# A change to a kernel

A Trainium2 kernel in raw Bass. Each change is traced through the code before it is run; then its result is given, and at the end why.

## The inputs

From the reference program:

~~~python
kernel_name = 'mk_recurrent_d1_jaxref_r8_1e2448'
~~~

The reference program's inputs, by name, type and shape:

~~~text
L0_attn_hidden_states: float32 [2, 512, 512]
L0_attn_in_proj_w: float32 [18560, 512]
L0_attn_conv_w: float32 [10240, 1, 4]
L0_attn_conv_b: float32 [10240]
L0_attn_dt_bias: float32 [128]
L0_attn_D: float32 [128]
L0_attn_norm_w: float32 [8192]
L0_attn_out_proj_w: float32 [512, 8192]
L0_ffn_w1: int32 [5504, 64]
L0_ffn_s1: float32 [11008]
L0_ffn_w2: int32 [5504, 64]
L0_ffn_s2: float32 [11008]
L0_ffn_w3: int32 [5504, 64]
L0_ffn_s3: float32 [11008]
~~~

## The kernel

This version passes the check below. Parts that the changes do not touch are left out, as marked.

~~~python
from contextlib import ExitStack
import concourse.bass as bass
from concourse import mybir
ALU = mybir.AluOpType
ACT = mybir.ActivationFunctionType
F32 = mybir.dt.float32
R32 = mybir.dt.float32r
I32 = mybir.dt.int32
P = 128
SEQS, SEQ, DIM = 2, 512, 512
KT = DIM // P
HEADS, HD = 128, 64
GROUPS, CHUNK = 8, 128
INTER = HEADS * HD
GCH = INTER // GROUPS
HALF = GCH // 2
GH = HEADS // GROUPS
NC = SEQ // CHUNK
TT = SEQS * SEQ // P
CONVS = GCH // P + 2
TILES = GCH // P
BODIES = SEQS * GROUPS
NQ = 4
Q_DT, Q_DEC, Q_CS, Q_CD = range(NQ)
EPS = 1e-5
DT_MIN, DT_MAX = 0.001, 100.0
HIDDEN = 1376
MT = HIDDEN // P
MREST = HIDDEN - MT * P
SH = 4
Q_BUFS = (2, 1, 1)
LN_TILES = [(0, 2), (2, 4), (4, 8)]
X_POS = [0, 2, 4, 5, 6, 7, 8, 9]
BC_POS = [1, 3]
class Body:
    def __init__(self, n, seq, group):
        self.n, self.seq, self.group = n, seq, group
    def plus(self, d):
        m = self.seq + d
        if m == self.seq:
            return self
        return Body(self.n + d, m % SEQS, self.group + m // SEQS if m // SEQS else self.group)
    def exists(self):
        return not isinstance(self.n, int) or 0 <= self.n < BODIES
    def is_number(self, n):
        return isinstance(self.n, int) and self.n == n
def at(body, k, d):
    k += d
    return body.plus(k // TILES), k % TILES
def wait(eng, sem, count):
    if isinstance(count, int) and count <= 0:
        return
    eng.wait_ge(sem, count)
FILL, DRAIN = Body(-1, 1, -1), Body(BODIES, 0, GROUPS)
def over_bodies(eng, step, ahead=None, drain=None):
    for n in range(BODIES):
        for k in range(TILES):
            step(Body(n, n % SEQS, n // SEQS), k)
            if n == BODIES - 1 and ahead:
                ahead(k)
    for k in range(3):
        if drain:
            drain(k)
        step(DRAIN, k)
def group_exists(group):
    return not isinstance(group, int) or 0 <= group < GROUPS
def gate_piece(body, k):
    if body.seq == 1 and k >= 2:
        group, pos = body.group + 1, k - 2
    elif body.seq == 0 and k < 2:
        group, pos = body.group, k + 6
    else:
        return []
    return [(group, pos)] if group_exists(group) else []
def out_piece(body, k):
    return [(body.group, k)] if body.seq == 0 and body.exists() else []
def bc_piece(body, k):
    nx = body.plus(1)
    return [(nx, k // 2 - 1)] if k in (2, 4) and nx.exists() else []
def split_mm(pe, dst, terms):
    for i, (a_hi, a_lo, b_hi, b_lo) in enumerate(terms):
        pe.matmul(dst, a_hi, b_hi, start=(i == 0), stop=False)
        pe.matmul(dst, a_hi, b_lo, start=False, stop=False)
        mm = pe.matmul(dst, a_lo, b_hi, start=False, stop=(i == len(terms) - 1))
    return mm
def by_head(ap):
    return ap.rearrange("p (c j d) -> p c j d", j=2, d=HD)
def per_token(hp, q, k, chunks):
    return (hp[:, q, k, :].rearrange("p (j c) -> p c j", j=2)[:, 0:chunks, :].unsqueeze(3)
            .broadcast_to((P, chunks, 2, HD)))
def build(nc, x, w_conv, w_gate, w_out, w_dt, conv_p, norm_p, head_p, consts, w1q, w1s, w3q, w3s,
          w2q, w2s, shifts, out):
    x_t = x.rearrange("b (t p) d -> (b t) p d", p=P)
    out_t = out.rearrange("b (t p) d -> (b t) p d", p=P)
    cs_d = nc.dram_tensor("cs_d", (SEQS, HEADS, SEQ), F32).ap()
    e_d = nc.dram_tensor("e_d", (SEQS, HEADS, SEQ), F32).ap()
    hp_d = nc.dram_tensor("hp_d", (SEQS, P, NQ, GROUPS, TILES, 2 * NC), F32).ap()
    mamba_d = nc.dram_tensor("mamba_d", (TT, P, DIM), F32).ap()
    with ExitStack() as ctx:
        def sem(name):
            return ctx.enter_context(nc.semaphore(name))
        def alloc(stack, name, shape, dt=F32):
            return stack.enter_context(nc.sbuf_tensor(name, [P] + shape, dt))
        sh = alloc(ctx, "sh", [2, SH], I32)
        rstd = alloc(ctx, "rstd", [NC])
        rstd_sum = alloc(ctx, "rstd_sum", [NC])
        neg_half = alloc(ctx, "neg_half", [8])
        one = alloc(ctx, "one", [1])
        nw_all = alloc(ctx, "nw_all", [GROUPS, TILES])
        dc_all = alloc(ctx, "dc_all", [GROUPS, TILES])
        cw_all = alloc(ctx, "cw_all", [GROUPS, CONVS, 5])
        alloc(ctx, "to_line", [40])
        ident = alloc(ctx, "ident", [P])
        mask = alloc(ctx, "mask", [P])
        xn_hi = alloc(ctx, "xn_hi", [KT, SEQS * SEQ], R32)
        xn_lo = alloc(ctx, "xn_lo", [KT, SEQS * SEQ], R32)
        main = ExitStack()
        conv_hi = [alloc(main, f"conv_hi{i}", [KT, P], R32) for i in range(3)]
        conv_lo = [alloc(main, f"conv_lo{i}", [KT, P], R32) for i in range(3)]
        raw_x = alloc(main, "raw_x", [2, DIM])
        raw_b = alloc(main, "raw_b", [DIM])
        raw_g = alloc(main, "raw_g", [DIM])
        raw_o = alloc(main, "raw_o", [DIM])
        z = alloc(main, "z", [3, SEQ])
        b_t = alloc(main, "b_t", [SEQ])
        gate_hi = [alloc(main, f"gate_hi{h}", [KT, HALF], R32) for h in range(2)]
        gate_lo = [alloc(main, f"gate_lo{h}", [KT, HALF], R32) for h in range(2)]
        c_t = alloc(main, "c_t", [2, SEQ])
        xt = alloc(main, "xt", [4, SEQ])
        gm = alloc(main, "gm", [NC, CHUNK])
        b_tok = alloc(main, "b_tok", [NC, P])
        gate = alloc(main, "gate", [4, SEQ])
        lm = [alloc(main, f"lm{i}", [2 * NC, CHUNK]) for i in range(3)]
        hp = [alloc(main, f"hp{h}", [NQ, TILES, 2 * NC]) for h in range(2)]
        pre = ExitStack()
        x_in = alloc(pre, "x_in", [TT, DIM])
        stage = alloc(pre, "stage", [NQ, GROUPS, TILES, 2 * NC])
        wdt_raw = alloc(pre, "wdt_raw", [KT, P])
        wdt_hi = alloc(pre, "wdt_hi", [KT, P], R32)
        qt = [alloc(pre, f"qt{q}", [TT, CHUNK]) for q in range(NQ)]
        ecs = alloc(pre, "ecs", [TT, CHUNK])
        soft = alloc(pre, "soft", [TT, CHUNK])
        wdt_lo = alloc(pre, "wdt_lo", [KT, P], R32)
        heads = alloc(pre, "heads", [3])
        d_row = alloc(pre, "d_row", [P])
        pick = alloc(pre, "pick", [2, P // 2])
        bn = alloc(pre, "bn", [TT, 6])
        mv = alloc(pre, "mv", [TT, 2])
        ln_r = alloc(pre, "ln_r", [TT])
        ones = alloc(pre, "ones", [CHUNK])
        pre.close()
        wout_hi, wout_lo = [], []
        for h in range(2):
            wout_hi.append(alloc(main, f"wout_hi{h}", [4, DIM], R32))
            wout_lo.append(alloc(main, f"wout_lo{h}", [4, DIM], R32))
            if h == 0:
                acc = alloc(main, "acc", [TT, DIM])
        sq = alloc(main, "sq", [SEQ])
        sq_sum = alloc(main, "sq_sum", [SEQ])
        y_hi = alloc(main, "y_hi", [2, SEQ], R32)
        y_lo = alloc(main, "y_lo", [2, SEQ], R32)
        yt = alloc(main, "yt", [2, SEQ])
        ec = [alloc(main, f"ec{i}", [(NC - 1) * CHUNK]) for i in range(2)]
        xdt = alloc(main, "xdt", [NC * P])
        xw = alloc(main, "xw", [(NC - 1) * P])
        state = alloc(main, "state", [NC - 1, P])
        main.close()
        q_raw = [[alloc(ctx, f"q_raw{i}{k}", [DIM], I32) for k in range(Q_BUFS[i])] for i in range(3)]
        q_s = [[alloc(ctx, f"q_s{i}{k}", [DIM]) for k in range(Q_BUFS[i])] for i in range(3)]
        up_hi = [[alloc(ctx, f"up_hi{i}{k}", [KT, P], R32) for k in range(2)] for i in range(2)]
        up_lo = [[alloc(ctx, f"up_lo{i}{k}", [KT, P], R32) for k in range(2)] for i in range(2)]
        w2_hi = alloc(ctx, "w2_hi", [MT + 1, DIM], R32)
        w2_lo = alloc(ctx, "w2_lo", [MT + 1, DIM], R32)
        h_hi = alloc(ctx, "h_hi", [MT + 1, SEQS * SEQ], R32)
        h_lo = alloc(ctx, "h_lo", [MT + 1, SEQS * SEQ], R32)
        fa = alloc(ctx, "fa", [2, DIM])
        fh = alloc(ctx, "fh", [2, DIM])
        bank = [ctx.enter_context(nc.psum_tensor(f"bank{i}", [P, 512], F32)) for i in range(8)]
        ps_a, ps_g, ps_x, ps_y = bank[0:4]
        ps_o = bank[4:8]
        qt_bank = bank[4:8]
        x_in_s = [sem(f"x_in_s{i}") for i in range(TT)]
        ident_in = sem("ident_in")
        small_in = sem("small_in")
        wdt_in = sem("wdt_in")
        bn_done = sem("bn_done")
        lnr_done = sem("lnr_done")
        xn_done = sem("xn_done")
        xnt_done = sem("xnt_done")
        xnhi_done = sem("xnhi_done")
        xnlo_done = sem("xnlo_done")
        wdt_s = sem("wdt_s")
        wdtlo_s = sem("wdtlo_s")
        dtp_done = sem("dtp_done")
        pick_done = sem("pick_done")
        dmm_done = sem("dmm_done")
        dc_done = sem("dc_done")
        pa = sem("pa")
        pd = sem("pd")
        dt_done, wg_done = sem("dt_done"), sem("wg_done")
        qt_tr = sem("qt_tr")
        qt_ev = sem("qt_ev")
        cs_out = [sem(f"cs_out{b}") for b in range(SEQS)]
        e_out = [sem(f"e_out{b}") for b in range(SEQS)]
        hp0_ev = sem("hp0_ev")
        hp_out = sem("hp_out")
        init_p = sem("init_p")
        rawx_in = [sem(f"rawx_in{i}") for i in range(2)]
        rawb_in = sem("rawb_in")
        rawg_in = sem("rawg_in")
        gate0_in = [sem(f"gate0_in{i}") for i in range(4)]
        rawo_in = sem("rawo_in")
        hp_in = [sem(f"hp_in{i}") for i in range(2)]
        row_in = [sem(f"row_in{i}") for i in range(3)]
        ec_in = [sem(f"ec_in{i}") for i in range(2)]
        whi_x, whi_b, whi_g, whi_o = sem("whi_x"), sem("whi_b"), sem("whi_g"), sem("whi_o")
        ws_o = sem("ws_o")
        wlo_x, wlo_b, wlo_g, wlo_o = sem("wlo_x"), sem("wlo_b"), sem("wlo_g"), sem("wlo_o")
        xp_done, bp_done = sem("xp_done"), sem("bp_done")
        tap0_x, tap0_b = sem("tap0_x"), sem("tap0_b")
        taps_x, taps_b = sem("taps_x"), sem("taps_b")
        xs_done, bs_done = sem("xs_done"), sem("bs_done")
        gate_done = sem("gate_done")
        gev_done = sem("gev_done")
        gs_done = sem("gs_done")
        gm_mm, gm_done = sem("gm_mm"), sem("gm_done")
        bt_mm, bt_done = sem("bt_mm"), sem("bt_done")
        ss_mm, rs_done, rv_done = sem("ss_mm"), sem("rs_done"), sem("rv_done")
        tx_done = sem("tx_done")
        xdt_done, xw_done = sem("xdt_done"), sem("xw_done")
        min_done, exp_done, sc_done = sem("min_done"), sem("exp_done"), sem("sc_done")
        yd_done, yo_done = sem("yd_done"), sem("yo_done")
        st_mm, st0_done, st1_done, st_done = sem("st_mm"), sem("st0_done"), sem("st1_done"), sem("st_done")
        y1_done, t0_done, add_done, yg_done = sem("y1_done"), sem("t0_done"), sem("add_done"), sem("yg_done")
        hi_done, lo_done, sq_done, sqa_done = sem("hi_done"), sem("lo_done"), sem("sq_done"), sem("sqa_done")
        o_done = sem("o_done")
        zero_done = sem("zero_done")
        acc_done = sem("acc_done")
        mamba_out = sem("mamba_out")
        q_in = [[sem(f"q_in{i}{k}") for k in range(Q_BUFS[i])] for i in range(3)]
        sh_in = sem("sh_in")
        nib_done = [sem(f"nib_done{i}") for i in range(3)]
        val_done = [sem(f"val_done{i}") for i in range(3)]
        fhi_done = [sem(f"fhi_done{i}") for i in range(3)]
        flo_done = [sem(f"flo_done{i}") for i in range(3)]
        up_done = sem("up_done")
        fs_done = sem("fs_done")
        fm_done = sem("fm_done")
        hhi_done = sem("hhi_done")
        hlo_done = sem("hlo_done")
        dn_done = sem("dn_done")
        g_done = sem("g_done")
        r1_done = sem("r1_done")
        r2_done = sem("r2_done")
        s_in = [sem(f"s_in{i}") for i in range(2)]
        o_out = [sem(f"o_out{i}") for i in range(2)]
        def sums(body):
            return ps_x if body.is_number(BODIES - 1) else ps_g
        half = [slice(NC * b, NC * (b + 1)) for b in range(SEQS)]
        def token_steps(eng, b):
            eng.wait_ge(pa, (N_SOFT + N_EXPS) * b + N_SOFT)
            eng.wait_ge(pd, N_PD * b + 1)
            eng.tensor_tensor(qt[Q_DT][:, half[b], :], qt[Q_DT][:, half[b], :], ecs[:, half[b], :],
                              ALU.add).then_inc(dt_done, 1)
            eng.wait_ge(dt_done, 3 * b + 1)
            eng.tensor_scalar(qt[Q_DT][:, half[b], :], qt[Q_DT][:, half[b], :], DT_MIN, DT_MAX, ALU.max,
                              ALU.min).then_inc(dt_done, 1)
            eng.wait_ge(dt_done, 3 * b + 2)
            eng.tensor_scalar(qt[Q_CD][:, half[b], :], qt[Q_DT][:, half[b], :], heads[:, 2:3], None,
                              ALU.mult).then_inc(dt_done, 1)
        block = ctx.enter_context(nc.Block())
        N_SOFT = 3
        N_EXPS = NC + 1
        N_PD = 1 + NC
        def gate_raw_tile(group, pos):
            return [raw_g[:, :], raw_o[:, :], gate[:, 2, :], gate[:, 3, :]][pos] if group == 0 and pos < 4 else raw_g[:, :]
        def wait_gate_piece(eng, group, pos):
            if group == 0 and pos < 4:
                eng.wait_ge(gate0_in[pos], 16)
            else:
                eng.wait_ge(rawg_in, 16 * (8 * group + pos - 3))
        def z_bc(body, i):
            return xt[:, 3, :] if body.n == 0 and i == 1 else z[:, 2, :]
        def gate_bank(body, k):
            return ps_g if body.exists() else (ps_y if k == 6 else ps_x)
        def wait_hp(eng, body):
            if body.n == 0:
                eng.wait_ge(hp0_ev, NQ)
            else:
                eng.wait_ge(hp_in[body.seq], 16 * (body.group + body.seq))
        def store_out(sp, t):
            sp.wait_ge(r2_done, t + 1)
            h = col_parts(t)[0]
            sp.dma_start(out_t[t][:, h], fh[:, t % 2, h]).then_inc(o_out[t % 2], 16)
        @block.sync
        def _(sp):
            for t in range(NC):
                sp.dma_start(x_in[:, t, :], x_t[t]).then_inc(x_in_s[t], 16)
            def load_hp(body):
                wait(sp, st_done, TILES * (body.n - 1))
                sp.dma_start(hp[body.seq][:, :, :, :], hp_d[body.seq, :, :, body.group]).then_inc(hp_in[body.seq], 16)
            def load_rows(body, k):
                bd, kr = at(body, k, 3)
                if bd.exists():
                    m = TILES * bd.n + kr
                    if bd.n < SEQS and kr == 0:
                        sp.wait_ge(cs_out[bd.n], 16)
                    wait(sp, yd_done, m - 2)
                    sp.dma_start(lm[m % 3][:, :, :].rearrange("p (j c) l -> p j (c l)", j=2),
                                 cs_d[bd.seq, GH * bd.group + 2 * kr:GH * bd.group + 2 * kr + 2, :]
                                 .partition_broadcast(P)).then_inc(row_in[m % 3], 16)
            def step(body, k):
                for bd, i in bc_piece(body, k + 1):
                    wait(sp, wlo_b, 2 * bd.n + i)
                    sp.dma_start(raw_b[:, :], w_conv[bd.group, BC_POS[i]]).then_inc(rawb_in, 16)
                bx, kx = at(body, k, 5)
                if bx.exists():
                    if kx > 0:
                        wait(sp, wlo_x, TILES * bx.n + kx - 1)
                    sp.dma_start(raw_x[:, kx % 2, :], w_conv[bx.group, X_POS[kx]]).then_inc(rawx_in[kx % 2], 16)
                nx = body.plus(1)
                if k == 3 and nx.exists() and body.n > 0:
                    load_hp(nx)
                load_rows(body, k)
                bd, ke = at(body, k, 1)
                if bd.exists():
                    if bd.n < SEQS and ke == 0:
                        sp.wait_ge(e_out[bd.n], 16)
                    wait(sp, add_done, TILES * bd.n + ke - 1)
                    for j in range(2):
                        sp.dma_start(ec[ke % 2][HD * j:HD * j + HD, :],
                                     e_d[bd.seq, GH * bd.group + 2 * ke + j, CHUNK:SEQ].partition_broadcast(HD)
                                     ).then_inc(ec_in[ke % 2], 16)
                bd, k1 = at(body, k, 1)
                for group, pos in out_piece(bd, k1):
                    wait(sp, wlo_o, TILES * group + pos)
                    if group == 0 and pos == 0:
                        sp.wait_ge(wlo_g, 2)
                    sp.dma_start(raw_o[:, :], w_out[group, pos]).then_inc(rawo_in, 16)
                for group, pos in gate_piece(bd, k1):
                    wait(sp, wlo_g, 8 * group + pos)
                    sp.dma_start(raw_g[:, :], w_gate[group, pos]).then_inc(rawg_in, 16)
                if k == 4 and body.is_number(0):
                    sp.wait_ge(hp_out, 16 * SEQS)
                    load_hp(nx)
                if k == 4 and body.is_number(BODIES - 1):
                    sp.wait_ge(acc_done, NC * (BODIES - 1))
                    sp.dma_start(mamba_d[0:NC].rearrange("t p d -> p t d"), acc[:, 0:NC, :]).then_inc(mamba_out, 16)
            def load_x(kx):
                wait(sp, wlo_x, kx - 1)
                sp.dma_start(raw_x[:, kx % 2, :], w_conv[0, X_POS[kx]]).then_inc(rawx_in[kx % 2], 16)
            def load_gate(pos):
                if pos < 4:
                    sp.dma_start(gate_raw_tile(0, pos), w_gate[0, pos]).then_inc(gate0_in[pos], 16)
                else:
                    sp.wait_ge(wlo_g, 1 if pos == 4 else pos)
                    sp.dma_start(raw_g[:, :], w_gate[0, pos]).then_inc(rawg_in, 16)
            sp.dma_start(wdt_raw[:, :, :], w_dt).then_inc(wdt_in, 16)
            sp.dma_start(raw_b[:, :], w_conv[0, BC_POS[0]]).then_inc(rawb_in, 16)
            load_gate(0)
            load_x(0)
# ... lines 362 to 376 left out
            def load_up(m, k, m_rows, parts=(0, 1)):
                for i in parts:
                    wq, ws = ((w1q, w1s), (w3q, w3s))[i]
                    kb = k % Q_BUFS[i]
                    wait(sp, flo_done[i], m + 1 - Q_BUFS[i])
                    v = [up_cols(t, m_rows) for t in (q_raw[i][kb], q_s[i][kb])]
                    sp.dma_start(v[0], wq[:, :, bass.ds(m * P, m_rows)]).then_inc(q_in[i][kb], 16)
                    sp.dma_start(v[1], ws[:, :, bass.ds(m * P, m_rows)]).then_inc(q_in[i][kb], 16)
            def load_down(m, m_rows):
                wait(sp, flo_done[2], m)
                sp.dma_start(q_raw[2][0][0:m_rows, :], w2q[bass.ds(m * P, m_rows), :]).then_inc(q_in[2][0], 16)
                sp.dma_start(q_s[2][0][0:m_rows, :], w2s[bass.ds(m * P, m_rows), :]).then_inc(q_in[2][0], 16)
            def ahead(s):
                if s == 4:
                    sp.wait_ge(xp_done, TILES * BODIES)
                    load_up(0, 0, P)
                if s == 5:
                    load_up(1, 1, P, (0,))
                    load_down(0, P)
                if s == 7:
                    load_up(1, 1, P, (1,))
# ... lines 398 to 401 left out
            def load_q(m, k, rows):
                load_up(m, k, rows)
                load_down(m - 1, P)
# ... lines 405 to 420 left out
        def _(pe):
            def fp32_chunks(dst, lhs, rhs, chunks):
                for c in chunks:
                    mm = pe.matmul(dst[:, c * P:(c + 1) * P], lhs(c), rhs(c), start=True, stop=True)
                return mm
            def project_bc(bd, i):
                pe.wait_ge(wlo_b, 2 * bd.n + i + 1)
                t = slice(bd.seq * SEQ, (bd.seq + 1) * SEQ)
                split_mm(pe, ps_g[:, :], [
                    (conv_hi[2][:, q, :], conv_lo[2][:, q, :], xn_hi[:, q, t], xn_lo[:, q, t])
                    for q in range(KT)]).then_inc(bp_done, 1)
            def y_off(body, k):
                n = TILES * body.n + k
                pv, kp = at(body, k, -1)
                if pv.exists():
                    pe.wait_ge(st_done, n)
                    pe.wait_ge(y1_done, n)
                    fp32_chunks(ps_y, lambda c: state[:, c - 1, :], lambda c: c_t[:, pv.seq, c * P:(c + 1) * P],
                                range(1, NC)).then_inc(yo_done, 1)
            def conv(body, k):
                bd, kx = at(body, k, 3)
                if bd.exists():
                    m = TILES * bd.n + kx
                    pe.wait_ge(wlo_x, m + 1)
                    wait(pe, taps_x, 3 * m)
                    t = slice(bd.seq * SEQ, (bd.seq + 1) * SEQ)
                    split_mm(pe, ps_a[:, :], [
                        (conv_hi[kx % 2][:, q, :], conv_lo[kx % 2][:, q, :], xn_hi[:, q, t], xn_lo[:, q, t])
                        for q in range(KT)]).then_inc(xp_done, 1)
            def y_diag(body, k):
# ... lines 451 to 469 left out
            def gate_mm(body, k):
                nx = body.plus(1)
                bd, kg = at(body, k, 2)
                if bd.exists():
# ... lines 474 to 486 left out
                    split_mm(pe, gate_bank(body, k)[:, :], [
                        (gate_hi[kg // 4][:, q, o], gate_lo[kg // 4][:, q, o], xn_hi[:, q, t], xn_lo[:, q, t])
                        for q in range(KT)]).then_inc(gate_done, 1)
            def out_mm(body, k):
# ... lines 491 to 552 left out
            def turn_x(body, k):
                n = TILES * body.n + k
                bd, k1 = at(body, k, 1)
                if bd.exists():
                    pe.wait_ge(xs_done, TILES * bd.n + k1 + 1)
                    wait(pe, st_done, n + 1)
                    for c in range(NC):
                        mm = pe.transpose(ps_x[:, c * P:(c + 1) * P], xt[:, k1 % 4, c * P:(c + 1) * P], ident[:, :])
                    mm.then_inc(tx_done, 1)
# ... lines 562 to 592 left out
            def turn(t):
                pe.wait_ge(xn_done, t + 1)
                wait(pe, xnlo_done, t - 3)
                for k in range(KT):
                    mm = pe.transpose(bank[4 + t % 4][:, k * P:(k + 1) * P], x_in[:, t, k * P:(k + 1) * P], ident[:, :])
                mm.then_inc(xnt_done, 1)
            def steps_dt(b, dst):
                t = slice(b * SEQ, (b + 1) * SEQ)
                pe.wait_ge(xnhi_done, NC * (b + 1))
                for w in (wdt_hi, wdt_lo):
                    for k in range(KT):
                        pe.matmul(dst[:, :], w[:, k, :], xn_hi[:, k, t], start=(w is wdt_hi and k == 0), stop=False)
                pe.wait_ge(xnlo_done, NC * (b + 1))
                for k in range(KT):
                    mm = pe.matmul(dst[:, :], wdt_hi[:, k, :], xn_lo[:, k, t], start=False, stop=(k == KT - 1))
                mm.then_inc(dtp_done, 1)
            def turn_q(b):
                for q in range(NQ):
                    for c in range(NC):
                        mm = pe.transpose(qt_bank[q][:, c * P:(c + 1) * P], qt[q][:, NC * b + c, :], ident[:, :])
                    mm.then_inc(qt_tr, 1)
            def second_values():
                pe.wait_ge(wg_done, 4)
                pe.wait_ge(qt_ev, NQ)
                turn_q(1)
# ... lines 618 to 650 left out
            def up(m, k, rows, b, i, last=1):
                t = slice(b * SEQ, (b + 1) * SEQ)
                pe.wait_ge(flo_done[i], m + 1)
                wait(pe, fm_done, 2 * m - 2 + b)
                mm = split_mm(pe, bank[4 * k + 2 * b + i][0:rows, :], [
                    (up_hi[i][k][:, kk, 0:rows], up_lo[i][k][:, kk, 0:rows], xn_hi[:, kk, t], xn_lo[:, kk, t])
                    for kk in range(KT)])
                if i == last:
                    mm.then_inc(up_done, 1)
# ... lines 660 to 663 left out
            def tile(m, k, rows):
                for b in range(SEQS):
                    for i in range(2):
                        up(m, k, rows, b, i)
# ... lines 668 to 686 left out
        def _(act):
            def round_x(body, k):
                bd, kx = at(body, k, 4)
                if bd.exists():
                    m = TILES * bd.n + kx
                    act.wait_ge(rawx_in[kx % 2], 16 * (TILES // 2 * bd.n + kx // 2 + 1))
                    wait(act, xp_done, m - 1)
                    act.activation(conv_hi[kx % 2][:, :, :], raw_x[:, kx % 2, :].rearrange("p (k j) -> p k j", k=KT),
                                   ACT.Copy).then_inc(whi_x, 1)
            def raw_bc(body, k):
                nx = body.plus(1)
                if k in (4, 5) and nx.exists():
                    i = k - 4
                    act.wait_ge(bp_done, 2 * nx.n + i + 1)
                    if not nx.is_number(0):
                        wait(act, bs_done, 2 * nx.n + i)
                    pos = BC_POS[i]
                    act.activation(z_bc(nx, i), ps_g[:, :], ACT.Identity, scale=cw_all[:, nx.group, pos, 3:4],
                                   bias=cw_all[:, nx.group, pos, 4:5]).then_inc(tap0_b, 1)
            def round_bc(body, k):
                for bd, i in bc_piece(body, k):
                    act.wait_ge(rawb_in, 16 * (2 * bd.n + i + 1))
                    wait(act, bp_done, 2 * bd.n + i)
                    act.activation(conv_hi[2][:, :, :], raw_b[:, :].rearrange("p (k j) -> p k j", k=KT),
                                   ACT.Copy).then_inc(whi_b, 1)
            def round_gate(body, k):
                for group, pos in gate_piece(body, k):
                    wait_gate_piece(act, group, pos)
                    wait(act, gate_done, 2 * TILES * (group - 1) + TILES + (4 if pos < 4 else 8))
                    act.activation(gate_hi[pos // 4][:, pos % 4, :], raw_g[:, :], ACT.Copy).then_inc(whi_g, 1)
            def round_out(body, k):
                for group, pos in out_piece(body, k):
# ... lines 719 to 733 left out
            def weights(body, k):
                round_x(body, k)
                raw_bc(body, k)
                round_bc(body, k)
                round_gate(body, k)
                round_out(body, k)
            def work_a(body, k):
                bd, k1 = at(body, k, 1)
                if bd.exists():
                    m = TILES * bd.n + k1
                    if k1 == 0:
                        wait_hp(act, bd)
                    act.wait_ge(min_done, m + 1)
                    for u in range(2 * NC):
                        e = act.activation(lm[m % 3][:, u, :], lm[m % 3][:, u, :], ACT.Exp,
                                           bias=hp[bd.seq][:, Q_CS, k1, u:u + 1])
                    e.then_inc(exp_done, 1)
            def silu_gate(bd, kg):
                m = TILES * bd.n + kg
                act.wait_ge(gev_done, m + 1)
                act.activation(gate[:, kg % 4, :], gate[:, kg % 4, :], ACT.Silu).then_inc(gs_done, 1)
            def silu_x(bd, kx):
                m = TILES * bd.n + kx
                act.wait_ge(taps_x, 3 * m + 3)
                wait(act, y1_done, m - 3)
                act.activation(xt[:, kx % 4, :], z[:, kx % 2, :], ACT.Silu).then_inc(xs_done, 1)
            def gate_raw(body, k):
                bd, kg = at(body, k, 2)
                if bd.exists():
                    m = TILES * bd.n + kg
                    act.wait_ge(gate_done, m + 1)
                    wait(act, yg_done, m - 3)
                    act.activation(gate[:, kg % 4, :], gate_bank(body, k)[:, :], ACT.Copy).then_inc(gev_done, 1)
            def silu_bc(nx, i):
                act.wait_ge(taps_b, 3 * (2 * nx.n + i) + 3)
                if i == 0:
                    wait(act, bt_mm, nx.n)
                else:
                    wait(act, yo_done, TILES * (nx.n - 1))
                act.activation(b_t[:, :] if i == 0 else c_t[:, nx.seq, :], z_bc(nx, i), ACT.Silu
                               ).then_inc(bs_done, 1)
            def raw_x_conv(body, k):
                bd, kx = at(body, k, 3)
                if bd.exists():
                    m = TILES * bd.n + kx
                    pos = X_POS[kx]
                    act.wait_ge(xp_done, m + 1)
                    wait(act, xs_done, m - 1)
                    act.activation(z[:, kx % 2, :], ps_a[:, :], ACT.Identity, scale=cw_all[:, bd.group, pos, 3:4],
                                   bias=cw_all[:, bd.group, pos, 4:5]).then_inc(tap0_x, 1)
            def silus(body, k):
                nx = body.plus(1)
                for d in range(2):
                    bd, kg = at(body, k, d)
                    if bd.exists():
                        silu_gate(bd, kg)
                bd, kx = at(body, k, 2)
                if bd.exists():
                    silu_x(bd, kx)
                if k in (4, 6) and nx.exists():
                    silu_bc(nx, k // 2 - 2)
            def late_silu(body, k):
                bd, kx = at(body, k, 3)
                if bd.exists():
                    silu_x(bd, kx)
            def work_b(body, k):
                raw_x_conv(body, k)
                rest(body, k)
# ... lines 802 to 822 left out
            def step(body, k):
                work_a(body, k)
                weights(body, k)
                work_b(body, k)
            def round_xn(b):
                for t in range(NC * b, NC * b + NC):
                    act.wait_ge(xnt_done, t + 1)
                    act.activation(xn_hi[:, :, t * P:(t + 1) * P],
                                   bank[4 + t % 4][:, :].rearrange("p (k j) -> p k j", k=KT), ACT.Copy
                                   ).then_inc(xnhi_done, 1)
            def softplus(b, src):
                soft_exp(b, src)
                soft_ln(b)
            def soft_exp(b, src):
                n_pa = (N_SOFT + N_EXPS) * b
                if b == 0:
                    act.wait_ge(small_in, 16 * 4)
                act.wait_ge(dtp_done, b + 1)
                act.activation(qt[Q_DEC][:, half[b], :].rearrange("p c l -> p (c l)"), src[:, :],
                               ACT.Abs, bias=heads[:, 0:1]).then_inc(pa, 1)
                act.wait_ge(pa, n_pa + 1)
                act.activation(soft[:, half[b], :], qt[Q_DEC][:, half[b], :], ACT.Exp, scale=-1.0).then_inc(pa, 1)
            def soft_ln(b):
                act.wait_ge(pa, (N_SOFT + N_EXPS) * b + 2)
                act.activation(ecs[:, half[b], :], soft[:, half[b], :], ACT.Ln, bias=1.0).then_inc(pa, 1)
            def send_sums(b):
                act.wait_ge(pd, N_PD * (b + 1))
                act.dma_start(cs_d[b].rearrange("h (c l) -> h c l", c=NC), qt[Q_CS][:, half[b], :]).then_inc(cs_out[b], 16)
            def decays(b):
                act.activation(ecs[:, half[b], :], qt[Q_CS][:, half[b], :], ACT.Exp).then_inc(pa, 1)
                for c in range(NC * b, NC * b + NC):
                    act.activation(qt[Q_DEC][:, c, :], qt[Q_CS][:, c, :], ACT.Exp, bias=qt[Q_CS][:, c, CHUNK - 1:CHUNK],
                                   scale=-1.0).then_inc(pa, 1)
                act.wait_ge(pa, (N_SOFT + N_EXPS) * b + N_SOFT + 1)
                act.dma_start(e_d[b].rearrange("h (c l) -> h c l", c=NC), ecs[:, half[b], :]).then_inc(e_out[b], 16)
            def stage_hp(b):
                if b:
                    act.wait_ge(hp_out, 16 * b)
                for q in (Q_CS, Q_CD):
                    act.wait_ge(qt_tr, NQ * b + q + 1)
                    act.activation(stage[:, q, :, :, :].rearrange("p g k (j c) -> p c (g k) j", c=NC),
                                   qt_bank[q][:, :].rearrange("p (c u j) -> p c u j", c=NC, j=2),
                                   ACT.Copy, scale=-1.0 if q == Q_CS else 1.0).then_inc(qt_ev, 1)
            def first_hp():
                for q in range(NQ):
                    act.wait_ge(qt_tr, q + 1)
                    act.activation(hp[0][:, q, :, :].rearrange("p k (j c) -> p c k j", c=NC),
                                   qt_bank[q][:, :].rearrange("p (c g k j) -> p g c k j", c=NC, g=GROUPS, j=2)[:, 0],
                                   ACT.Copy, scale=-1.0 if q == Q_CS else 1.0).then_inc(hp0_ev, 1)
# ... lines 872 to 910 left out
            def send_hp(k):
                for b in range(SEQS):
                    if k == 2 * b + 1:
                        act.wait_ge(qt_ev, NQ * (b + 1))
                        act.dma_start(hp_d[b], stage[:, :, :, :, :]).then_inc(hp_out, 16)
# ... lines 916 to 938 left out
            def step(body, k):
                if body.n == 0 and k < 4:
                    first_steps(body, k)
                else:
                    work_a(body, k)
                    weights(body, k)
                    work_b(body, k)
            def unpack(m, k, h, rows, parts):
                for i in parts:
                    act.wait_ge(val_done[i], m + 1)
                    if i < 2:
                        wait(act, up_done, 2 * m - 2)
                        act.activation(up_hi[i][k][:, :, 0:rows],
                                       up_cols(q_s[i][k % Q_BUFS[i]], rows),
                                       ACT.Copy).then_inc(fhi_done[i], 1)
                    else:
                        act.activation(w2_hi[0:rows, m, :], q_s[i][0][0:rows, :], ACT.Copy).then_inc(fhi_done[i], 1)
            def ahead(s):
                if s == 5:
                    act.wait_ge(bs_done, 2 * BODIES)
                    act.wait_ge(wlo_g, 8 * GROUPS)
                    act.wait_ge(wlo_o, TILES * GROUPS)
                if s in (5, 6):
                    unpack(0, 0, 0, P, UP[s - 5:s - 4])
            def drain(k):
                if k == 1:
                    unpack(1, 1, 0, P, UP)
# ... lines 966 to 968 left out
            def silus_up(m, k, rows):
                for b in range(SEQS):
                    act.wait_ge(up_done, 2 * m + b + 1)
                    wait(act, fm_done, 2 * m + b - 1)
                    act.activation(fa[0:rows, b, :], bank[4 * k + 2 * b][0:rows, :], ACT.Silu).then_inc(fs_done, 1)
            def hidden(m, k, rows):
                for b in range(SEQS):
                    act.wait_ge(fm_done, 2 * m + b + 1)
                    act.activation(h_hi[0:rows, m, b * SEQ:(b + 1) * SEQ], fh[0:rows, b, :],
                                   ACT.Copy).then_inc(hhi_done, 1)
# ... lines 979 to 991 left out
            def taps(bd, pos, dst, src, ready, done, i):
                dve.wait_ge(ready, i + 1)
                for d in range(1, 4):
                    if d > 1:
                        dve.wait_ge(done, 3 * i + d - 1)
                    dve.scalar_tensor_tensor(dst[:, d:SEQ], src[:, 0:SEQ - d], cw_all[:, bd.group, pos, 3 - d:4 - d],
                                             dst[:, d:SEQ], ALU.mult, ALU.add).then_inc(done, 1)
            def mask_gm(body, k):
                n = TILES * body.n + k
                nx = body.plus(1)
                if k == 7 and nx.exists():
                    dve.wait_ge(gm_mm, nx.n + 1)
                    wait(dve, sc_done, n + 1)
                    dve.tensor_tensor(gm[:, :, :], ps_g[:, :].rearrange("p (c l) -> p c l", c=NC),
                                      mask[:, :].unsqueeze(1).broadcast_to((P, NC, CHUNK)), ALU.mult
                                      ).then_inc(gm_done, 1)
            def smallest(body, k):
                bd, kr = at(body, k, 2)
                if bd.exists():
                    m = TILES * bd.n + kr
                    if kr == 0:
                        wait_hp(dve, bd)
                    dve.wait_ge(row_in[m % 3], 16 * (m // 3 + 1))
                    dve.scalar_tensor_tensor(lm[m % 3][:, :, :],
                                             hp[bd.seq][:, Q_CS, kr, :].unsqueeze(2).broadcast_to((P, 2 * NC, CHUNK)),
                                             -1.0, lm[m % 3][:, :, :], ALU.mult, ALU.min).then_inc(min_done, 1)
            def scores(body, k):
                bd, k1 = at(body, k, 1)
                if bd.exists():
                    m = TILES * bd.n + k1
                    dve.wait_ge(exp_done, m + 1)
                    if k1 == 0:
                        dve.wait_ge(gm_done, bd.n + 1)
                    lm_c = lm[m % 3][:, :, :].rearrange("p (j c) l -> p j (c l)", j=2)
                    dve.scalar_tensor_tensor(lm_c, lm_c, 1.0, gm[:, :, :].rearrange("p c l -> p (c l)").unsqueeze(1)
                                             .broadcast_to((P, 2, SEQ)), ALU.mult, ALU.mult).then_inc(sc_done, 1)
# ... lines 1028 to 1108 left out
            def moments(g):
                for t in range(*LN_TILES[g]):
                    dve.wait_ge(x_in_s[t], 16)
                    dve.bn_stats(bn[:, t, :], x_in[:, t, :]).then_inc(bn_done, 1)
            def combine(g):
                first, end = LN_TILES[g]
                for t in range(first, end):
                    dve.wait_ge(bn_done, first + t + 1)
                    dve.bn_aggr(mv[:, t, :], bn[:, t, :]).then_inc(bn_done, 1)
            def norm(g):
                dve.wait_ge(lnr_done, 2 * g + 2)
                for t in range(*LN_TILES[g]):
                    dve.tensor_scalar(x_in[:, t, :], x_in[:, t, :], mv[:, t, 0:1], ln_r[:, t:t + 1], ALU.subtract,
                                      ALU.mult).then_inc(xn_done, 1)
            def low_xn(b):
                for t in range(NC * b, NC * b + NC):
                    dve.wait_ge(xnhi_done, t + 1)
                    o = slice(t * P, (t + 1) * P)
                    dve.tensor_tensor(xn_lo[:, :, o], bank[4 + t % 4][:, :].rearrange("p (k j) -> p k j", k=KT),
                                      xn_hi[:, :, o].bitcast(F32), ALU.subtract).then_inc(xnlo_done, 1)
            def relu_dt(b, src):
                dve.wait_ge(pa, (N_SOFT + N_EXPS) * b + 1)
                dve.tensor_scalar(qt[Q_DT][:, half[b], :].rearrange("p c l -> p (c l)"), src[:, :],
                                  heads[:, 0:1], 0.0, ALU.add, ALU.max).then_inc(pd, 1)
            def cumulate(b):
                dve.wait_ge(dt_done, 3 * (b + 1))
                for c in range(NC * b, NC * b + NC):
                    dve.tensor_tensor_scan(qt[Q_CS][:, c, :], ones[:, :], qt[Q_CD][:, c, :], 0.0, ALU.mult,
                                           ALU.add).then_inc(pd, 1)
            def stage_hp(b):
                if b:
                    dve.wait_ge(hp_out, 16 * b)
                for q in (Q_DT, Q_DEC):
                    dve.wait_ge(qt_tr, NQ * b + q + 1)
                    if b == 0:
                        dve.wait_ge(hp0_ev, q + 1)
                    dve.tensor_copy(stage[:, q, :, :, :].rearrange("p g k (j c) -> p c (g k) j", c=NC),
                                    qt_bank[q][:, :].rearrange("p (c u j) -> p c u j", c=NC, j=2)).then_inc(qt_ev, 1)
# ... lines 1147 to 1204 left out
            def ahead(s):
                if s in (5, 6):
                    unpack(0, 0, 0, P, UP[s - 5:s - 4])
            def drain(k):
                if k == 1:
                    unpack(1, 1, 0, P, UP)
            over_bodies(dve, step, ahead, drain=drain)
            unpack(0, 0, 0, P, DOWN)
            def hidden(m, k, rows):
                for b in range(SEQS):
                    dve.wait_ge(fs_done, 2 * m + b + 1)
                    wait(dve, hlo_done, 2 * m + b - 1)
                    dve.tensor_tensor(fh[0:rows, b, :], bank[4 * k + 2 * b + 1][0:rows, :], fa[0:rows, b, :],
                                      ALU.mult).then_inc(fm_done, 1)
# ... lines 1219 to 1228 left out
        def _(pool):
            pool.memset(neg_half[:, :], -0.5).then_inc(init_p, 1)
            pool.memset(one[:, :], 1.0).then_inc(init_p, 1)
            def deviation(g):
                t = slice(*LN_TILES[g])
                pool.wait_ge(bn_done, 2 * LN_TILES[g][1])
                pool.tensor_scalar(ln_r[:, t], mv[:, t, 1], EPS, None, ALU.add).then_inc(lnr_done, 1)
                if g == 0:
                    pool.wait_ge(init_p, 1)
                pool.wait_ge(lnr_done, 2 * g + 1)
                pool.tensor_tensor(ln_r[:, t], ln_r[:, t], neg_half[:, t], ALU.pow).then_inc(lnr_done, 1)
            def weigh(b):
                pool.wait_ge(pa, (N_SOFT + N_EXPS) * (b + 1))
                pool.wait_ge(pd, N_PD * (b + 1))
                pool.tensor_tensor(qt[Q_DEC][:, half[b], :], qt[Q_DEC][:, half[b], :], qt[Q_DT][:, half[b], :],
                                   ALU.mult).then_inc(wg_done, 1)
                pool.tensor_copy(qt[Q_CD][:, half[b], :],
                                 ecs[:, half[b], CHUNK - 1:CHUNK].broadcast_to((P, NC, CHUNK))).then_inc(wg_done, 1)
            def low_x(kx):
                pool.wait_ge(whi_x, kx + 1)
                pool.tensor_tensor(conv_lo[kx % 2][:, :, :], raw_x[:, kx % 2, :].rearrange("p (k j) -> p k j", k=KT),
                                   conv_hi[kx % 2][:, :, :].bitcast(F32), ALU.subtract).then_inc(wlo_x, 1)
            def low_bc(i):
                pool.wait_ge(whi_b, i + 1)
                pool.tensor_tensor(conv_lo[2][:, :, :], raw_b[:, :].rearrange("p (k j) -> p k j", k=KT),
                                   conv_hi[2][:, :, :].bitcast(F32), ALU.subtract).then_inc(wlo_b, 1)
            def split_gate(pos):
                wait_gate_piece(pool, 0, pos)
                pool.tensor_copy(gate_hi[pos // 4][:, pos % 4, :], gate_raw_tile(0, pos)).then_inc(whi_g, 1)
                pool.wait_ge(whi_g, pos + 1)
                pool.tensor_tensor(gate_lo[pos // 4][:, pos % 4, :], gate_raw_tile(0, pos),
                                   gate_hi[pos // 4][:, pos % 4, :].bitcast(F32), ALU.subtract).then_inc(wlo_g, 1)
            def low_y(body, k):
                n = TILES * body.n + k
                kp = at(body, k, -1)[1]
                pool.wait_ge(hi_done, n)
                wait(pool, o_done, n - 2)
                pool.tensor_tensor(y_lo[:, kp % 2, :], yt[:, kp % 2, :], y_hi[:, kp % 2, :].bitcast(F32),
                                   ALU.subtract).then_inc(lo_done, 1)
            def step(body, k):
# ... lines 1269 to 1285 left out
                if bd.exists():
                    pool.wait_ge(whi_x, TILES * bd.n + kx + 1)
                    pool.tensor_tensor(conv_lo[kx % 2][:, :, :],
                                       raw_x[:, kx % 2, :].rearrange("p (k j) -> p k j", k=KT),
                                       conv_hi[kx % 2][:, :, :].bitcast(F32), ALU.subtract).then_inc(wlo_x, 1)
                if n == 2:
                    weigh(1)
                for bd, i in bc_piece(body, k):
                    pool.wait_ge(whi_b, 2 * bd.n + i + 1)
                    pool.tensor_tensor(conv_lo[2][:, :, :], raw_b[:, :].rearrange("p (k j) -> p k j", k=KT),
                                       conv_hi[2][:, :, :].bitcast(F32), ALU.subtract).then_inc(wlo_b, 1)
                if n == 1:
                    pool.wait_ge(pd, SEQS * N_PD)
                for group, pos in gate_piece(body, k):
                    pool.wait_ge(whi_g, 8 * group + pos + 1)
                    pool.tensor_tensor(gate_lo[pos // 4][:, pos % 4, :], raw_g[:, :],
                                       gate_hi[pos // 4][:, pos % 4, :].bitcast(F32), ALU.subtract).then_inc(wlo_g, 1)
                for group, pos in out_piece(body, k):
                    pool.wait_ge(whi_o, TILES * group + pos + 1)
# ... lines 1305 to 1336 left out
            def unpack(m, k, h, rows, parts):
                for i in parts:
                    pool.wait_ge(fhi_done[i], m + 1)
                    if i < 2:
                        pool.tensor_tensor(up_lo[i][k][:, :, 0:rows], up_cols(q_s[i][k % Q_BUFS[i]], rows), up_hi[i][k][:, :, 0:rows].bitcast(F32),
                                           ALU.subtract).then_inc(flo_done[i], 1)
                    else:
                        pool.tensor_tensor(w2_lo[0:rows, m, :], q_s[i][0][0:rows, :], w2_hi[0:rows, m, :].bitcast(F32),
                                           ALU.subtract).then_inc(flo_done[i], 1)
            def ahead(s):
                if s in (5, 6):
                    unpack(0, 0, 0, P, UP[s - 5:s - 4])
            def drain(k):
                if k == 2:
                    unpack(1, 1, 0, P, UP)
# ... lines 1352 to 1354 left out
            def hidden(m, k, rows):
                for b in range(SEQS):
                    t = slice(b * SEQ, (b + 1) * SEQ)
                    pool.wait_ge(hhi_done, 2 * m + b + 1)
                    pool.tensor_tensor(h_lo[0:rows, m, t], fh[0:rows, b, :], h_hi[0:rows, m, t].bitcast(F32),
                                       ALU.subtract).then_inc(hlo_done, 1)
            staggered(pool, unpack, hidden)
def up_cols(t, rows):
    return t[:, :].rearrange("p (k j) -> p k j", k=KT)[:, :, 0:rows]
def over_tiles(eng, tile, first=1):
    if first == 1:
        tile(1, 1, P)
    with eng.Fori(1, MT // 2) as i:
        for k in range(2):
            tile(i * 2 + k, k, P)
    tile(MT, MT % 2, MREST)
def col_parts(t):
    return [slice(0, DIM // 2), slice(DIM // 2, DIM)] if t == TT - 1 else [slice(0, DIM)]
UP, DOWN = (0, 1), (2,)
# ... lines 1374 to 1393 left out
def kernel(**inputs):
# ... lines 1395 to 1404 left out
    def conv_order(x, b, c, axis):
        parts = np.split(x, 8, axis)
        return np.concatenate([parts[0], b, parts[1], c] + parts[2:], axis)
    w_conv = conv_order(x_w, b_w, c_w, 2).reshape(KT, P, GROUPS, CONVS, P).transpose(2, 3, 1, 0, 4)
    w_gate = g_w.reshape(KT, P, GROUPS, 2, HALF).transpose(2, 3, 0, 1, 4)
    w_out = a["attn_out_proj_w"].T.reshape(GROUPS, 8, P, DIM)
    w_dt = wt[:, 2 * INTER + 2 * GROUPS * P:].reshape(KT, P, HEADS).transpose(1, 0, 2)
# ... lines 1412 to 1420 left out
    def up(w, s):
        q = w.reshape(HIDDEN, KT, 64).transpose(2, 1, 0)
        sc = s.reshape(HIDDEN, KT, 2).transpose(2, 1, 0)
        return (np.broadcast_to(q[None], (2, 64, KT, HIDDEN)).reshape(P, KT, HIDDEN),
                np.broadcast_to(sc[:, None], (2, 64, KT, HIDDEN)).reshape(P, KT, HIDDEN))
# ... lines 1426 to 1437 left out
    for name, v in ins.items():
        arrays[name + "_dram"] = v = keep(v)
        args[name] = nc.dram_tensor(name + "_dram", v.shape, mybir.dt.from_np(v.dtype), kind="ExternalInput").ap()
    args["out"] = nc.dram_tensor("out_dram", (SEQS, SEQ, DIM), F32, kind="ExternalOutput").ap()
# ... lines 1442 to 1444 left out
~~~

## The check

Each version is built for the chip and then run in the instruction-level simulator with its race detector on. The run must end, and the outputs must be finite and agree with the reference within bounds. A version can fail by a data race, a semaphore race, a deadlock, NaN or inf, wrong values, a read of memory that it has not written, or a refusal by the build. The simulator fills memory that was never written with NaN and refuses most reads of bytes that still belong to an earlier tile.

## Change 1, to the kernel above

~~~diff
--- before.py
+++ after.py
@@ -115,16 +115,31 @@
         xn_hi = alloc(ctx, "xn_hi", [KT, SEQS * SEQ], R32)
         xn_lo = alloc(ctx, "xn_lo", [KT, SEQS * SEQ], R32)
         main = ExitStack()
-        conv_hi = [alloc(main, f"conv_hi{i}", [KT, P], R32) for i in range(3)]
-        conv_lo = [alloc(main, f"conv_lo{i}", [KT, P], R32) for i in range(3)]
+        def shift(name):
+            alloc(main, name, [8])
+        conv_hi, conv_lo = [], []
+        for i in range(3):
+            if i == 1:
+                shift("sh_ch")
+            conv_hi.append(alloc(main, f"conv_hi{i}", [KT, P], R32))
+        for i in range(3):
+            if i < 2:
+                shift(f"sh_cl{i}")
+            conv_lo.append(alloc(main, f"conv_lo{i}", [KT, P], R32))
         raw_x = alloc(main, "raw_x", [2, DIM])
         raw_b = alloc(main, "raw_b", [DIM])
         raw_g = alloc(main, "raw_g", [DIM])
         raw_o = alloc(main, "raw_o", [DIM])
         z = alloc(main, "z", [3, SEQ])
         b_t = alloc(main, "b_t", [SEQ])
-        gate_hi = [alloc(main, f"gate_hi{h}", [KT, HALF], R32) for h in range(2)]
-        gate_lo = [alloc(main, f"gate_lo{h}", [KT, HALF], R32) for h in range(2)]
+        gate_hi, gate_lo = [], []
+        for h in range(2):
+            shift(f"sh_gh{h}")
+            gate_hi.append(alloc(main, f"gate_hi{h}", [KT, HALF], R32))
+        for h in range(2):
+            shift(f"sh_gl{h}")
+            gate_lo.append(alloc(main, f"gate_lo{h}", [KT, HALF], R32))
+        shift("sh_c")
         c_t = alloc(main, "c_t", [2, SEQ])
         xt = alloc(main, "xt", [4, SEQ])
         gm = alloc(main, "gm", [NC, CHUNK])
@@ -134,6 +149,7 @@
         hp = [alloc(main, f"hp{h}", [NQ, TILES, 2 * NC]) for h in range(2)]
         pre = ExitStack()
         x_in = alloc(pre, "x_in", [TT, DIM])
+        alloc(pre, "sh_st", [8])
         stage = alloc(pre, "stage", [NQ, GROUPS, TILES, 2 * NC])
         wdt_raw = alloc(pre, "wdt_raw", [KT, P])
         wdt_hi = alloc(pre, "wdt_hi", [KT, P], R32)
@@ -141,6 +157,7 @@
         ecs = alloc(pre, "ecs", [TT, CHUNK])
         soft = alloc(pre, "soft", [TT, CHUNK])
         wdt_lo = alloc(pre, "wdt_lo", [KT, P], R32)
+        alloc(pre, "sh_h", [40])
         heads = alloc(pre, "heads", [3])
         d_row = alloc(pre, "d_row", [P])
         pick = alloc(pre, "pick", [2, P // 2])
@@ -152,12 +169,15 @@
         wout_hi, wout_lo = [], []
         for h in range(2):
             wout_hi.append(alloc(main, f"wout_hi{h}", [4, DIM], R32))
+            shift(f"sh_o{h}")
             wout_lo.append(alloc(main, f"wout_lo{h}", [4, DIM], R32))
+            shift(f"sh_p{h}")
             if h == 0:
                 acc = alloc(main, "acc", [TT, DIM])
         sq = alloc(main, "sq", [SEQ])
         sq_sum = alloc(main, "sq_sum", [SEQ])
         y_hi = alloc(main, "y_hi", [2, SEQ], R32)
+        shift("sh_y")
         y_lo = alloc(main, "y_lo", [2, SEQ], R32)
         yt = alloc(main, "yt", [2, SEQ])
         ec = [alloc(main, f"ec{i}", [(NC - 1) * CHUNK]) for i in range(2)]
~~~

### Trace

1. The diff, in order.
 - Hunk 1: pads of 8 floats before conv_hi1, conv_lo0, conv_lo1, gate_hi0/1, gate_lo0/1 and c_t, all in `main`.
 - Hunk 2: pad `sh_st` (8) between x_in and stage, in `pre`.
 - Hunk 3: pad `sh_h` (40) before heads, in `pre`.
 - Hunk 4: `sh_o0/1`, `sh_p0/1` around the wout buffers, and `sh_y` between y_hi and y_lo, in `main`.
 No instruction, semaphore, PSUM bank, shape or index changes; only SBUF addresses move.

2. Space, in floats per partition. The context part is sh, rstd, rstd_sum, neg_half and one at 8 each when padded to 32 bytes (40), plus 64 + 64 + 400 + 40 + 128 + 128 + 4096 + 4096 = 9056.
 Main before `pre` was 25600; eight pads make it 25664. The part after `pre.close()` was 18432; five pads make it 18472. The total is 9056 + 25664 + 18472 = 53192 floats, or 212768 bytes. The Trainium skill gives about 208 KiB usable (224 less 16 of DMA scratch), which is 212992. That leaves very little, but it fits. The feed-forward buffers end at 44032, below 44136.

3. The real subject is overlay. `pre.close()` hands its bytes to wout, acc, sq and y; `main.close()` hands all of main to q_raw through fh. Formerly borders coincided; now they are off by a few floats. Pads have no accessor.

4. New layout from the base of `pre`: x_in 0–4096, stage 4104–6152, wdt_raw –6664, wdt_hi –7176, qt0 –8200, qt1 –9224, qt2 –10248, qt3 –11272, ecs –12296, soft –13320, wdt_lo –13832, heads from 13872, ones ending by about 14336.
 Over it: wout_hi0 0–2048, wout_lo0 2056–4104, acc 4112–8208, wout_hi1 8208–10256, wout_lo1 10264–12312, sq 12320–12832, sq_sum 12832–13344, y_hi 13344–14368.
 wout_lo0 ends exactly where stage begins, so it meets no live stage bytes. The small tensors still lie wholly inside y_hi.

5. New pairs: does acc meet qt1 too early? acc's last 8 floats are the first 8 of `qt[Q_DEC][:, 0, :]`, sequence 0. Their last reader is `turn_q(0)`, and acc's own upper half already lies over qt0, including the sequence 1 half. `turn_q(1)` follows `turn_q(0)` on PE, where matmuls complete in order, so a write safe against qt0 is safe here. The zeroing line itself is left out.

6. wout_hi1's last 8 floats meet `qt[Q_CD]` of sequence 0, read by `turn_q(0)`. The buffer already covered qt1 and qt2 of both sequences, transposed no earlier than that. wout_lo1's last 16 floats meet soft of sequence 0, whose last reader is `soft_ln(0)` early in the prologue; pos 7 is reached at body 0, k = 7. Both close by dependence.

7. Does sq meet the wrong half of soft? Sequence 1 of soft starts at 12808, and sq ends at 12832, so 24 floats of sq now lie on soft of sequence 1. Formerly sq lay on sequence 0 only, and sq_sum on sequence 1.
 `soft_ln(1)` must end before the first sq. Pool at n == 1 has `pool.wait_ge(pd, SEQS * N_PD)` = 10. That needs `cumulate(1)`, which waits for dt_done 6, which `token_steps` grants only after pa reaches N_SOFT of sequence 1, after `soft_ln(1)`. The sums of squares of tile 0 need yg of tile 0. Their exact issue is left out; no unordered printed pair appears. This stays the least certain point on this side.

8. sq_sum and wdt_lo: 24 floats at 13320–13344. wdt_lo is read by `steps_dt(1)`. That matmul precedes dtp_done 2, hence pa of sequence 1, hence the same pd wait. y_hi, written at nearly the same time, already covered wdt_lo.

9. The second overlay, early part. q_raw00 0–512, q_raw01 512–1024, q_raw10 1024–1536, q_raw20 1536–2048, q_s 2048–4096. New tails: conv_hi1 under q_raw10, conv_hi2 under q_raw20, conv_lo0 under q_s00, conv_lo1 under q_s01, conv_lo2 under q_s10, raw_x[0] under q_s20.
 `sp.wait_ge(xp_done, TILES * BODIES)` = 128 precedes all. The last conv waited for wlo_x 128, so ACT and Pool had finished raw_x; earlier projections finished on PE in order. Closed.

10. up_hi00 4096–4608 now meets raw_x[1]'s tail (ends 4120). ACT waits for val_done[0], which depends on the loads behind xp_done 128. up_hi10 meets raw_g's tail (5120–5144) and raw_o; ACT has `wlo_g` 64 and `wlo_o` 64 at s == 5. up_hi11 meets raw_o's tail and z0, and is written only in drain k == 1.

11. up_lo00 6144–6656 meets z0's tail (to 6168) besides z1. Pool writes after fhi_done[0], an ACT instruction issued after ACT's step (15, 5); `silu_x` of tile 7, which reads z1, and tile 6's read of z0 are earlier on that strict FIFO queue. The DVE taps precede both through taps_x. up_lo10 meets z2's tail, last read by `silu_bc` in body 14. up_lo01 and up_lo11 are written in drain k == 2. Closed.

12. w2_lo starts at 13824 and now meets gate_lo0's tail (ends 13872). PE read gate_lo0 for kg 0–3, finished by body 15, k = 1; the DOWN unpack is after the bodies. h_hi from 19456 meets gm's tail, b_tok and gate, after the drain. acc moved up by 80 (29696 to 29776), so each h_hi or h_lo row meets the same or lower acc tiles than before, stored no later.

13. fa 41984–43008 met ec and xdt; yt now spans 41064–42088, so fa[:, 0, :] meets the tail of yt[1], used by tile 127. Could ACT write fa while Pool reads yt in `low_y` at DRAIN k = 0? up_done for b = 0 can come before the last out_mm, since banks 0 and 1 are free early. ACT writes fa only in `silus_up`, used with the staggered part after the drain.
 DVE issues `unpack(0, 0, 0, P, DOWN)` only after its own drain, which ends with the last acc sum. That sum needs o_done, hence lo_done 128. The ACT lines joining the drain to `silus_up` are left out, so this link is not fully visible; nothing printed breaks it.

14. Alignment: 32-byte pads keep every 4-byte operand aligned, and no partition start or access pattern changes.

15. Weighing: no certain failure appears. The riskiest new accesses are fa over yt[1], closed as far as visible by the drain and its DOWN unpack, and sq over soft of sequence 1, closed by the pd wait and the yg dependence. Space fits, with very little left. A pass is forecast, with a residual risk of a data race.

Verdict before the run: it passes the check (chance of passing: 77 in 100).

### Result

The version passed the check. It also gave the right result on a Trainium2 chip.

## Why change 1 passed

A near version failed with a data race:

~~~text
RaceCondition: Single-core race (core 0)
WRITE(y_hi) without proper synchronization with prior op READ(heads) which is DVE instruction #87, but this WRITE is only synchronized with DVE instructions through #84.
Prior Instruction I-16557 : DVE TensorScalarPtr wait:S[dt_done]>=5 out=[dt.float32@qt3_set+512:[[1024, 128], [1, 512]]] in=[dt.float32@qt0_set+512:[[1024, 128], [1, 512]], dt.float32@heads_set+2:[[3, 128], [1, 1]]] op0=AluOpType.mult reverse0=False op1=AluOpType.bypass reverse1=False apply_transpose=False is_tensor_scalar_addr=False is_scalar_tensor_tensor=False is_tensor_tensor_scan=False negate_second_output=False  update:S[dt_done]++1
[cut]
~~~

From that version to this one:

~~~diff
--- before.py
+++ after.py
@@ -150,4 +150,5 @@
         pre = ExitStack()
         x_in = alloc(pre, "x_in", [TT, DIM])
+        alloc(pre, "sh_st", [8])
         stage = alloc(pre, "stage", [NQ, GROUPS, TILES, 2 * NC])
         wdt_raw = alloc(pre, "wdt_raw", [KT, P])
@@ -157,4 +158,5 @@
         soft = alloc(pre, "soft", [TT, CHUNK])
         wdt_lo = alloc(pre, "wdt_lo", [KT, P], R32)
+        alloc(pre, "sh_h", [40])
         heads = alloc(pre, "heads", [3])
         d_row = alloc(pre, "d_row", [P])
~~~

The weak place is the overlay of `heads` by `y_hi`, which is used one row at a time (`y_hi[:, kp % 2, :]`). In floats from the base of `pre`, `y_hi` is 13344–14368, so row 0 ends at 13856.

In the near version `heads` starts at 13824, inside row 0. The reader that the message names is DVE #87, the third line of `token_steps` for sequence 1 (`heads[:, 2:3]`, waiting `dt_done` >= 5). The message says the `y_hi` write was ordered only through DVE #84. That write is likely tile 0's, since row 0 serves even tiles.

Here `alloc(pre, "sh_st", [8])` and `alloc(pre, "sh_h", [40])` move `heads` to 13872, inside row 1, which tile 1 writes first. Before the change `y_hi` was 13312–14336 and `heads` began at 13824, exactly where row 1 began. The later row protected it there, and the two pads restore that. `sh_h` does most of it: alone it gives 13864, `sh_st` alone 13832 (neither run).

The deciding rule is the message's: a write over reused bytes must be ordered after their last reader. The row arithmetic is the code's. The waits that order tile 1 after DVE #87 are partly left out.

The trace in hindsight. The forecast was right, but its deciding reasons missed this risk. Step 4 placed `heads` at 13872 and stopped at "wholly inside y_hi"; the row boundary at 13856 was not tested, and step 15 named `fa` and `sq` instead. Recounting gives the same offsets and the same 212768 bytes. Steps 5, 7, 11 and 13 rested partly on left-out lines. Steps 7 and 8 leaned on the pd wait: the near message shows that it did not order that `y_hi` write, since pd of 10 implies DVE #87 is done. Whether it orders `sq` is not printed. The simulator pass settles those overlaps for the checker, and the correct chip run shows no harm in that run.

To carry over. When pads move buffers that reuse freed SBUF, compute which row or slice of the new buffer covers each old small tensor, and check the order of that row's first write, not of the buffer as a whole.
